# A change to a kernel

A Trainium2 kernel in Tile for eight cores. Each change is traced through the code before it is run; then its result is given, and at the end why.

## The inputs

From the reference program:

~~~python
kernel_name = 'mk_seq_postln_d1_jaxref_r8_8f351b'
~~~

The reference program's inputs, by name, type and shape, before any split over the cores:

~~~text
L0_attn_x: bfloat16 [8, 512, 128]
L0_attn_Wq: bfloat16 [128, 1024]
L0_attn_Wk: bfloat16 [128, 1024]
L0_attn_Wv: bfloat16 [128, 1024]
L0_attn_Wo: bfloat16 [1024, 128]
L0_attn_null_k: bfloat16 [1, 16, 1, 64]
L0_attn_null_v: bfloat16 [1, 16, 1, 64]
L0_attn_logit_scale: bfloat16 [16]
L0_ffn_wg: bfloat16 [32, 128]
L0_ffn_w1: bfloat16 [32, 128, 128]
L0_ffn_w2: bfloat16 [32, 128, 128]
L0_ffn_w3: bfloat16 [32, 128, 128]
L0_ffn_sw1: bfloat16 [128, 128]
L0_ffn_sw2: bfloat16 [128, 128]
L0_ffn_sw3: bfloat16 [128, 128]
~~~

## The kernel

This version passes the check below. Lines that stand in the diff are not repeated here, as marked.

~~~python
# ... lines 1 to 5 stand in the diff
BF16 = mybir.dt.bfloat16
ACT = mybir.ActivationFunctionType
ALU = mybir.AluOpType
AX = mybir.AxisListType
T, C, H, D = 512, 128, 16, 64
# ... lines 11 to 21 stand in the diff
    nc = tc.nc
    x_d = ins["L0_attn_x"]
    out_d = outs[0]
    with contextlib.ExitStack() as es:
        cp = es.enter_context(tc.sbuf_pool(name="const", bufs=1))
# ... lines 27 to 347 stand in the diff
~~~

## The check

Each version is built for the chip and then run in the instruction-level simulator with its race detector on. The run must end, and the outputs must be finite and agree with the reference within bounds. A version can fail by a data race, a semaphore race, a deadlock, NaN or inf, wrong values, a read of memory that it has not written, or a refusal by the build. The simulator fills memory that was never written with NaN and refuses most reads of bytes that still belong to an earlier tile. Tile gives a tile its slot at its first write; tiles of one tag take their slots in the order in which the code first writes them, while other ready work may be reordered; a deadlock over slots is found when the kernel is built.

## Change 1, to the kernel above

~~~diff
--- before.py
+++ after.py
@@ -1,5 +1,4 @@
 import contextlib
-import math
 import concourse.bass as bass
 from concourse import mybir
 F32 = mybir.dt.float32
@@ -11,11 +10,12 @@
 NT = 4
 E, K, G = 32, 4, 8
 CAP = 640
-SHIFT = 50.0
+SHIFT = 55.0
 EPS = 1e-5
-GROUPS = [list(range(0, 6)), list(range(6, 12)), list(range(12, 16))]
-OFF = [0, 512, 896, 1152]
 RG = [list(range(8))]
+OFFA = [0, 256]
+OFFB = [384, 640, 896, 1152]
+ORDER = ["A0", "B0", "A1", "B1", "A2", "A3", "B2", "A4", "A5", "B3", "A6", "A7", "B4", "B5", "B6", "B7"]
 def input_shard_spec():
     return {"L0_attn_x": (("core_a", "core_b", "hbm"), None, None)}
 def kernel(tc, ins, outs):
@@ -27,321 +27,452 @@
         wk = es.enter_context(tc.sbuf_pool(name="work", bufs=2))
         at_es = contextlib.ExitStack()
         at = at_es.enter_context(tc.sbuf_pool(name="att", bufs=1))
-        x_sb = cp.tile([128, NT, C], BF16, name="x_sb")
-        nc.sync.dma_start(out=x_sb[:], in_=x_d[0].rearrange("(i p) c -> p i c", p=128))
-        ls16 = cp.tile([128, H], BF16, name="ls16")
-        nc.scalar.dma_start(out=ls16[:], in_=ins["L0_attn_logit_scale"][:].unsqueeze(0).to_broadcast([128, H]))
+        pa = es.enter_context(tc.psum_pool(name="pa", bufs=2))
+        x_sb = at.tile([128, NT, C], BF16, name="x_sb")
         wq = at.tile([128, H, D], BF16, name="wq")
         wkk = at.tile([128, H * D], BF16, name="wkk")
         wv = at.tile([128, H * D], BF16, name="wv")
         wqf = wq[:].rearrange("p h d -> p (h d)")
-        nc.scalar.dma_start(out=wqf, in_=ins["L0_attn_Wq"][:, :])
-        nc.sync.dma_start(out=wkk[:], in_=ins["L0_attn_Wk"][:, :])
-        nc.sync.dma_start(out=wv[:], in_=ins["L0_attn_Wv"][:, :])
+        ls16 = at.tile([128, H], BF16, name="ls16")
         nkb = at.tile([128, H, D], BF16, name="nkb")
-        nc.scalar.dma_start(out=nkb[:], in_=ins["L0_attn_null_k"][0, :, 0, :].unsqueeze(0).to_broadcast([128, H, D]))
         nv_raw = at.tile([16, H, 65], BF16, name="nv_raw")
-        nc.vector.memset(nv_raw[:], 1.0)
-        nc.scalar.dma_start(out=nv_raw[:, :, 0:64],
-                            in_=ins["L0_attn_null_v"][0, :, 0, :].unsqueeze(0).to_broadcast([16, H, D]))
         wo = at.tile([128, 8, C], BF16, name="wo")
-        nc.scalar.dma_start(out=wo[:], in_=ins["L0_attn_Wo"].rearrange("(k p) c -> p k c", p=128))
-        wg_n = cp.tile([32, C], BF16, name="wg_n")
-        nc.scalar.dma_start(out=wg_n[:], in_=ins["L0_ffn_wg"][:, :])
+        wg_n = at.tile([32, C], BF16, name="wg_n")
         w1 = cp.tile([128, E + 1, 128], BF16, name="w1")
         w3 = cp.tile([128, E + 1, 128], BF16, name="w3")
         w2 = cp.tile([128, E + 1, 128], BF16, name="w2")
+        z1 = cp.tile([128, 1], F32, name="z1")
+        z2 = cp.tile([128, 1], F32, name="z2")
+        nc.vector.memset(z1[:], 0.0)
+        nc.sync.dma_start(out=x_sb[:], in_=x_d[0].rearrange("(i p) c -> p i c", p=128))
+        nc.scalar.dma_start(out=wqf[:, 0:256], in_=ins["L0_attn_Wq"][:, 0:256])
+        nc.sync.dma_start(out=wkk[:, 0:256], in_=ins["L0_attn_Wk"][:, 0:256])
+        nc.scalar.dma_start(out=ls16[:], in_=ins["L0_attn_logit_scale"][:].unsqueeze(0).to_broadcast([128, H]))
+        nc.sync.dma_start(out=wv[:], in_=ins["L0_attn_Wv"][:, :])
+        nc.scalar.dma_start(out=wqf[:, 256:1024], in_=ins["L0_attn_Wq"][:, 256:1024])
+        nc.sync.dma_start(out=wkk[:, 256:1024], in_=ins["L0_attn_Wk"][:, 256:1024])
+        nc.scalar.dma_start(out=nkb[:], in_=ins["L0_attn_null_k"][0, :, 0, :].unsqueeze(0).to_broadcast([128, H, D]))
+        nc.gpsimd.memset(nv_raw[:, :, 64:65], 1.0)
+        nc.sync.dma_start(out=nv_raw[:, :, 0:64],
+                          in_=ins["L0_attn_null_v"][0, :, 0, :].unsqueeze(0).to_broadcast([16, H, D]))
+        nc.scalar.activation(z2[:], z1[:], ACT.Exp)
+        nc.sync.dma_start(out=wo[:], in_=ins["L0_attn_Wo"].rearrange("(k p) c -> p k c", p=128))
+        nc.sync.dma_start(out=wg_n[:], in_=ins["L0_ffn_wg"][:, :])
+        for c0 in range(0, E, 8):
+            for (w, nm) in ((w1, "L0_ffn_w1"), (w3, "L0_ffn_w3")):
+                nc.sync.dma_start(out=w[:, c0:c0 + 8, :], in_=ins[nm][c0:c0 + 8].rearrange("e d h -> d e h"))
         for (w, sh) in ((w1, "L0_ffn_sw1"), (w3, "L0_ffn_sw3"), (w2, "L0_ffn_sw2")):
             nc.sync.dma_start(out=w[:, E, :], in_=ins[sh][:, :])
         for c0 in range(0, E, 8):
-            for (w, nm) in ((w1, "L0_ffn_w1"), (w3, "L0_ffn_w3"), (w2, "L0_ffn_w2")):
-                nc.sync.dma_start(out=w[:, c0:c0 + 8, :], in_=ins[nm][c0:c0 + 8].rearrange("e d h -> d e h"))
+            nc.sync.dma_start(out=w2[:, c0:c0 + 8, :], in_=ins["L0_ffn_w2"][c0:c0 + 8].rearrange("e d h -> d e h"))
         ones = cp.tile([128, 128], BF16, name="ones")
         nc.gpsimd.memset(ones[:], 1.0)
         ident = cp.tile([128, 128], BF16, name="ident")
         nc.gpsimd.affine_select(out=ident[:], in_=ones[:], compare_op=ALU.is_equal, fill=0.0, base=0,
                                 pattern=[[-1, 128]], channel_multiplier=1)
-        qs = cp.tile([128, 8], F32, name="qs")
-        lsv = ls16[:].rearrange("p (j two) -> p two j", two=2)
-        nc.gpsimd.tensor_copy(qs[0:64, :], lsv[0:64, 0, :])
-        nc.gpsimd.tensor_copy(qs[64:128, :], lsv[64:128, 1, :])
-        nc.scalar.activation(qs[:], qs[:], ACT.Exp)
-        qs16 = cp.tile([128, H], F32, name="qs16")
-        nc.scalar.activation(qs16[:], ls16[:], ACT.Exp)
-        wnp = at.tile([128, H, D], F32, name="wnp")
-        nc.gpsimd.tensor_tensor(wnp[:], wq[:], nkb[:], ALU.mult)
+        vaug = at.tile([128, NT, H, 65], BF16, name="vaug")
+        nc.vector.memset(vaug[:, :, :, 64:65], 1.0)
         nvbd = at.tile([128, H, 65], BF16, name="nvbd")
         nc.vector.memset(nvbd[:], 0.0)
         wnb = at.tile([128, 2, 128], BF16, name="wnb")
         nc.vector.memset(wnb[:], 0.0)
-        vaug = at.tile([128, NT, H, 65], BF16, name="vaug")
-        nc.vector.memset(vaug[:, :, :, 64:65], 1.0)
+        qs = at.tile([128, 8, 2], F32, name="qs")
+        qs16 = at.tile([128, H], F32, name="qs16")
+        nc.vector.memset(qs[:], 1.0)
+        nc.scalar.activation(qs16[:], ls16[:], ACT.Exp)
+        qv = qs16[:].rearrange("p (j two) -> p two j", two=2)
+        nc.vector.tensor_scalar(qs[0:64, :, 0], qv[0:64, 0, :], 0.125, None, ALU.mult)
+        nc.vector.tensor_scalar(qs[64:128, :, 0], qv[64:128, 1, :], 0.125, None, ALU.mult)
+        wnp = at.tile([128, H, D], F32, name="wnp")
+        nc.gpsimd.tensor_tensor(wnp[:], wq[:], nkb[:], ALU.mult)
+        nc.gpsimd.tensor_tensor(wnp[:, :, 0:32], wnp[:, :, 0:32], wnp[:, :, 32:64], ALU.add)
         nc.gpsimd.affine_select(out=nvbd[0:16], in_=nv_raw[:], compare_op=ALU.is_equal, fill=0.0, base=0,
                                 pattern=[[-1, H], [0, 65]], channel_multiplier=1)
         upper = cp.tile([128, 128], BF16, name="upper")
-        nc.gpsimd.affine_select(out=upper[:], in_=ones[:], compare_op=ALU.is_ge, fill=0.0, base=0,
-                                pattern=[[1, 128]], channel_multiplier=-1)
-        rt = cp.tile([128, 8, 8], F32, name="rt")
-        nc.gpsimd.memset(rt[:], 1.0)
-        nc.gpsimd.affine_select(out=rt[:], in_=rt[:], compare_op=ALU.is_gt, fill=0.0, base=0,
-                                pattern=[[1, 8], [-1, 8]], channel_multiplier=0)
+        identf = cp.tile([128, 128], F32, name="identf")
         half = cp.tile([128, 4], F32, name="half")
-        nc.gpsimd.memset(half[:], -0.5)
         epst = cp.tile([128, 1], F32, name="epst")
-        nc.gpsimd.memset(epst[:], EPS)
-        pid = nc.vector.partition_id()
+        rmask = cp.tile([128, 128], F32, name="rmask")
+        rt = cp.tile([128, 8], F32, name="rt")
+        def late_consts():
+            nc.gpsimd.affine_select(out=upper[:], in_=ones[:], compare_op=ALU.is_ge, fill=0.0, base=0,
+                                    pattern=[[1, 128]], channel_multiplier=-1)
+            nc.gpsimd.tensor_copy(identf[:], ident[:])
+            nc.gpsimd.memset(half[:], -0.5)
+            nc.gpsimd.memset(epst[:], EPS)
+            nc.gpsimd.memset(rt[:], 1.0 / 16.0)
+            nc.gpsimd.affine_select(out=rt[:], in_=rt[:], compare_op=ALU.is_gt, fill=0.0, base=0,
+                                    pattern=[[16, 8]], channel_multiplier=-1)
+            pid = nc.vector.partition_id()
+            nc.vector.tensor_copy(rmask[:], rt[:, bass.ds(pid, 1)].to_broadcast([128, 128]))
         xT = at.tile([128, T], BF16, name="xT")
-        qT = at.tile([128, 8, T], BF16, name="qT")
-        kT = at.tile([128, 8, T], BF16, name="kT")
+        qk = at.tile([128, 8, 2, T], BF16, name="qk")
         pT = at.tile([128, 8, 2, 1280], BF16, name="pT")
         pnull = at.tile([128, T], BF16, name="pnull")
-        rl = at.tile([128, NT, H], F32, name="rl")
-        yn = at.tile([128, NT, H, D], BF16, name="yn")
-        yT = at.tile([128, NT, 8, 128], BF16, name="yT")
+        rl = at.tile([128, 8, NT, 2], F32, name="rl")
+        yn = at.tile([128, 8, NT, 2, D], BF16, name="yn")
+        yT = at.tile([128, 8, T], BF16, name="yT")
         xr = at.tile([128, NT, C], F32, name="xr")
         x1 = at.tile([128, NT, C], F32, name="x1")
-        x1b = at.tile([128, NT, 2, C], BF16, name="x1b")
-        x1T = cp.tile([128, 2, T], BF16, name="x1T")
-        wgT = cp.tile([128, E], BF16, name="wgT")
-        with tc.psum_pool(name="pa", bufs=2) as pa:
-            ps = pa.tile([128, T], BF16, name="ps_xT", tag="y")
-            for i in range(NT):
-                nc.tensor.transpose(ps[:, i * 128:(i + 1) * 128], x_sb[:, i, :], ident[:])
-            nc.vector.tensor_copy(xT[:], ps[:])
-            def proj(p):
-                q = pa.tile([128, T], F32, name="pq", tag="pj")
-                nc.tensor.matmul(q[:], wqf[:, p * 128:(p + 1) * 128], xT[:], start=True, stop=True)
-                nc.vector.tensor_scalar(qT[:, p, :], q[:], qs[:, p:p + 1], 0.125, ALU.mult, ALU.mult)
-                k = pa.tile([128, T], F32, name="pk", tag="pj")
-                nc.tensor.matmul(k[:], wkk[:, p * 128:(p + 1) * 128], xT[:], start=True, stop=True)
-                nc.vector.tensor_copy(kT[:, p, :], k[:])
-            def vproj(i):
-                for hf in range(2):
-                    v = pa.tile([128, T], F32, name="pv", tag="pj")
-                    nc.tensor.matmul(v[:], xT[:, i * 128:(i + 1) * 128], wv[:, hf * 512:(hf + 1) * 512],
-                                     start=True, stop=True)
-                    nc.vector.tensor_copy(vaug[:, i, hf * 8:hf * 8 + 8, 0:64], v[:].rearrange("p (h d) -> p h d", d=64))
-            def scores(p):
-                for blk in ((0,), (1,), (2, 3)):
-                    sc = pa.tile([128, 2, T], F32, name="sc", tag="sc")
-                    o = 0
-                    for j in blk:
-                        n = T - 128 * j
-                        for hh in range(2):
-                            r = slice(64 * hh, 64 * hh + 64)
-                            nc.tensor.matmul(sc[:, hh, o:o + n], kT[r, p, j * 128:(j + 1) * 128], qT[r, p, j * 128:T],
-                                             start=True, stop=True)
-                        o += n
-                    nc.scalar.activation(pT[:, p, :, OFF[blk[0]]:OFF[blk[0]] + o], sc[:, :, 0:o], ACT.Exp, bias=-SHIFT)
-                    for j in blk:
-                        dv = pT[:, p, :, OFF[j]:OFF[j] + 128]
+        x1b = cp.tile([128, 2, T], BF16, name="x1b")
+        x1f = cp.tile([128, T], F32, name="x1f")
+        wgT = cp.tile([128, E], F32, name="wgT")
+        ps = pa.tile([128, T], BF16, name="ps_xT", tag="y")
+        for i in range(NT):
+            nc.tensor.transpose(ps[:, i * 128:(i + 1) * 128], x_sb[:, i, :], ident[:])
+        nc.vector.tensor_copy(xT[:], ps[:])
+        def proj(p):
+            q = pa.tile([128, 2, T], F32, name="pq", tag="pj", bufs=1)
+            nc.tensor.matmul(q[:, 0, :], wqf[:, p * 128:(p + 1) * 128], xT[:], start=True, stop=True)
+            nc.tensor.matmul(q[:, 1, :], wkk[:, p * 128:(p + 1) * 128], xT[:], start=True, stop=True)
+            nc.vector.tensor_tensor(qk[:, p, :, :], q[:], qs[:, p, :].unsqueeze(2).to_broadcast([128, 2, T]), ALU.mult)
+        def vproj(i, eng=None):
+            v = pa.tile([128, 2, T], F32, name="pv", tag="pj", bufs=1)
+            for hf in range(2):
+                nc.tensor.matmul(v[:, hf, :], xT[:, i * 128:(i + 1) * 128], wv[:, hf * 512:(hf + 1) * 512],
+                                 start=True, stop=True)
+            dst = vaug[:, i, :, 0:64]
+            src = v[:].rearrange("p f (h d) -> p (f h) d", d=64)
+            if eng == "act":
+                nc.scalar.copy(dst, src)
+            else:
+                nc.vector.tensor_copy(dst, src)
+        def scores(u):
+            p = int(u[1])
+            if u[0] == "A":
+                ops = [[(0, 0, 256, 0), (1, 128, 256, 256)]]
+            else:
+                ops = [[(0, 256, 512, 384), (1, 256, 512, 640)], [(2, 256, 512, 896), (3, 384, 512, 1152)]]
+            for blocks in ops:
+                sc = pa.tile([128, 2, T], F32, name="sc", tag="sc")
+                o = 0
+                for (j, t0, t1, off) in blocks:
+                    for hh in range(2):
+                        r = slice(64 * hh, 64 * hh + 64)
+                        nc.tensor.matmul(sc[:, hh, o:o + t1 - t0], qk[r, p, 1, j * 128:(j + 1) * 128], qk[r, p, 0, t0:t1],
+                                         start=True, stop=True)
+                    o += t1 - t0
+                off0 = blocks[0][3]
+                nc.scalar.activation(pT[:, p, :, off0:off0 + o], sc[:, :, 0:o], ACT.Exp, bias=-SHIFT)
+                for (j, t0, t1, off) in blocks:
+                    if t0 == j * 128:
+                        dv = pT[:, p, :, off:off + 128]
                         nc.gpsimd.affine_select(out=dv, in_=dv, compare_op=ALU.is_ge, fill=0.0, base=0,
                                                 pattern=[[0, 2], [1, 128]], channel_multiplier=-1)
-            def av(gi, i):
-                g = GROUPS[gi]
-                ng = len(g)
-                yp = pa.tile([128, 6, 65], F32, name="yp", tag="y")
-                for a, h in enumerate(g):
+        def blk(p, hh, j, i):
+            if i < 2:
+                o = OFFA[j] + (i * 128 - (0, 128)[j])
+            else:
+                o = OFFB[j] + (i * 128 - (256, 256, 256, 384)[j])
+            return pT[:, p, hh, o:o + 128]
+        def av(u):
+            p = int(u[1])
+            i0 = 0 if u[0] == "A" else 2
+            yp = pa.tile([128, 2, 2, 65], F32, name="yp", tag="y")
+            first = True
+            for ii in range(2):
+                i = i0 + ii
+                for hh in range(2):
                     for j in range(i + 1):
-                        o = OFF[j] + (i - j) * 128
-                        nc.tensor.matmul(yp[:, a, :], pT[:, h // 2, h % 2, o:o + 128], vaug[:, j, h, :],
-                                         start=(a == 0 and j == 0), stop=False, skip_group_check=True)
-                nc.tensor.matmul(yp[:, 0:ng, :], pnull[:, i * 128:(i + 1) * 128], nvbd[:, g[0]:g[0] + ng, :],
+                        nc.tensor.matmul(yp[:, ii, hh, :], blk(p, hh, j, i), vaug[:, j, 2 * p + hh, :],
+                                         start=first, stop=False, skip_group_check=True)
+                        first = False
+                nc.tensor.matmul(yp[:, ii, :, :], pnull[:, i * 128:(i + 1) * 128], nvbd[:, 2 * p:2 * p + 2, :],
                                  start=False, stop=True, skip_group_check=True)
-                r = rl[:, i, g[0]:g[0] + ng].unsqueeze(2)
-                nc.vector.reciprocal(r, yp[:, 0:ng, 64:65])
-                nc.vector.tensor_tensor(yn[:, i, g[0]:g[0] + ng, :], yp[:, 0:ng, 0:64], r.to_broadcast([128, ng, 64]), ALU.mult)
-            def null_key():
-                wn = at.tile([128, H], F32, name="wn")
-                nc.vector.reduce_sum(wn[:], wnp[:], axis=AX.X)
-                nc.vector.scalar_tensor_tensor(wn[:], wn[:], 0.125, qs16[:], ALU.mult, ALU.mult)
-                nc.vector.tensor_copy(wnb[:, 0, 0:H], wn[:])
-                nc.vector.tensor_tensor(wnb[:, 1, 0:H], wn[:], wnb[:, 0, 0:H], ALU.subtract)
-                np_ = pa.tile([128, T], F32, name="np_", tag="y")
-                for q in range(2):
-                    nc.tensor.matmul(np_[:], wnb[:, q, :], xT[:], start=(q == 0), stop=(q == 1))
-                nc.scalar.activation(pnull[:], np_[:], ACT.Exp, bias=-SHIFT)
-            proj(0)
-            proj(1)
+            r = rl[:, p, i0:i0 + 2, :].unsqueeze(3)
+            nc.vector.reciprocal(r, yp[:, :, :, 64:65])
+            nc.vector.tensor_tensor(yn[:, p, i0:i0 + 2, :, :], yp[:, :, :, 0:64], r.to_broadcast([128, 2, 2, 64]), ALU.mult)
+        def tr(u, eng="act"):
+            p = int(u[1])
+            i0 = 0 if u[0] == "A" else 2
+            tp = pa.tile([128, 2, 128], BF16, name="tp", tag="y")
+            for ii in range(2):
+                nc.tensor.transpose(tp[:, ii, :], yn[:, p, i0 + ii, :, :], ident[:])
+            dst = yT[:, p, i0 * 128:(i0 + 2) * 128]
+            src = tp[:].rearrange("p a b -> p (a b)")
+            if eng == "act":
+                nc.scalar.copy(dst, src)
+            else:
+                nc.vector.tensor_copy(dst, src)
+        def wo_mm(ao, hf, p, first):
+            for ii in range(2):
+                i = 2 * hf + ii
+                nc.tensor.matmul(ao[:, ii, :], yT[:, p, i * 128:(i + 1) * 128], wo[:, p, :],
+                                 start=(first and ii == 0), stop=(p == 7), skip_group_check=True)
+        def ln1(hf, ao):
+            s2 = slice(2 * hf, 2 * hf + 2)
+            nc.vector.tensor_tensor(xr[:, s2, :], ao, x_sb[:, s2, :], ALU.add)
+            st = wk.tile([128, 2, 6], F32, name="st", tag="st")
+            mv = wk.tile([128, 2, 2], F32, name="mv", tag="mv")
+            rs = wk.tile([128, 2], F32, name="rs", tag="rs")
+            for ii in range(2):
+                nc.vector.bn_stats(st[:, ii, :], xr[:, 2 * hf + ii, :])
+            for ii in range(2):
+                nc.vector.bn_aggr(mv[:, ii, :], st[:, ii, :])
+            nc.vector.tensor_scalar(rs[:], mv[:, :, 1], EPS, None, ALU.add)
+            nc.gpsimd.tensor_tensor(rs[:], rs[:], half[:, 0:2], ALU.pow)
+            for ii in range(2):
+                nc.vector.tensor_scalar(x1[:, 2 * hf + ii, :], xr[:, 2 * hf + ii, :], mv[:, ii, 0:1], rs[:, ii:ii + 1],
+                                        ALU.subtract, ALU.mult)
+            xp = pa.tile([128, 2, 128], F32, name="xp", tag="y")
+            for ii in range(2):
+                nc.tensor.transpose(xp[:, ii, :], x1[:, 2 * hf + ii, :], identf[:])
+            hs = slice(hf * 256, hf * 256 + 256)
+            xpf = xp[:].rearrange("p a b -> p (a b)")
+            nc.scalar.copy(x1b[:, 0, hs], xpf)
+            nc.vector.tensor_copy(x1f[:, hs], xpf)
+            nc.gpsimd.tensor_tensor(x1b[:, 1, hs], x1f[:, hs], x1b[:, 0, hs], ALU.subtract)
+        def null_key():
+            wn = at.tile([128, H], F32, name="wn")
+            nc.vector.reduce_sum(wn[:], wnp[:, :, 0:32], axis=AX.X)
+            nc.vector.scalar_tensor_tensor(wn[:], wn[:], 0.125, qs16[:], ALU.mult, ALU.mult)
+            nc.vector.tensor_copy(wnb[:, 0, 0:H], wn[:])
+            nc.vector.tensor_tensor(wnb[:, 1, 0:H], wn[:], wnb[:, 0, 0:H], ALU.subtract)
+            np_ = pa.tile([128, T], F32, name="np_", tag="y")
+            for q in range(2):
+                nc.tensor.matmul(np_[:], wnb[:, q, :], xT[:], start=(q == 0), stop=(q == 1))
+            nc.scalar.activation(pnull[:], np_[:], ACT.Exp, bias=-SHIFT)
+        proj(0)
+        pend_y, pend_x = [], []
+        nproj, nv = 1, 0
+        aob = None
+        trd, wob = set(), [0]
+        def flush_x():
+            for w_ in pend_x:
+                tr(w_)
+                trd.add(w_)
+            pend_x.clear()
+        def wo_b():
             for p in range(8):
-                scores(p)
-                if p + 2 < 8:
-                    proj(p + 2)
-                if p < 4:
-                    vproj(p)
-                if p == 2:
-                    null_key()
-                if p == 3:
-                    av(0, 0)
-                    av(0, 1)
-                if p == 4:
-                    av(0, 2)
-                    av(0, 3)
-                if p == 6:
-                    av(1, 0)
-                    av(1, 1)
-                if p == 7:
-                    av(1, 2)
-                    av(1, 3)
-            wps = pa.tile([128, E], BF16, name="wps", tag="pj")
-            nc.tensor.transpose(wps[:], wg_n[:], ident[0:32, 0:32])
-            nc.vector.tensor_copy(wgT[:], wps[:])
-            for i in range(NT):
-                av(2, i)
-                tp = pa.tile([128, 8, 128], BF16, name="tp", tag="sc")
-                for kk in range(8):
-                    nc.tensor.transpose(tp[:, kk, :], yn[:, i, 2 * kk:2 * kk + 2, :], ident[:])
-                nc.scalar.copy(yT[:, i, :, :], tp[:])
-                ao = pa.tile([128, C], F32, name="ao", tag="pj")
-                for kk in range(8):
-                    nc.tensor.matmul(ao[:], yT[:, i, kk, :], wo[:, kk, :], start=(kk == 0), stop=(kk == 7))
-                nc.vector.tensor_tensor(xr[:, i, :], ao[:], x_sb[:, i, :], ALU.add)
-                st = wk.tile([128, 6], F32, name="st", tag="st")
-                mv = wk.tile([128, 2], F32, name="mv", tag="mv")
-                rs = wk.tile([128, 1], F32, name="rs", tag="rs")
-                nc.vector.bn_stats(st[:], xr[:, i, :])
-                nc.vector.bn_aggr(mv[:], st[:])
-                nc.vector.tensor_scalar(rs[:], mv[:, 1:2], EPS, None, ALU.add)
-                nc.gpsimd.tensor_tensor(rs[:], rs[:], half[:, 0:1], ALU.pow)
-                nc.vector.tensor_scalar(x1[:, i, :], xr[:, i, :], mv[:, 0:1], rs[:], ALU.subtract, ALU.mult)
-                nc.scalar.copy(x1b[:, i, 0, :], x1[:, i, :])
-                nc.vector.tensor_tensor(x1b[:, i, 1, :], x1[:, i, :], x1b[:, i, 0, :], ALU.subtract)
-                xp = pa.tile([128, 2, 128], BF16, name="xp", tag="pj")
-                for q in range(2):
-                    nc.tensor.transpose(xp[:, q, :], x1b[:, i, q, :], ident[:])
-                nc.scalar.copy(x1T[:, :, i * 128:(i + 1) * 128], xp[:])
+                if f"B{p}" in trd and p == wob[0]:
+                    wo_mm(aob, 1, p, p == 0)
+                    wob[0] += 1
+        def step():
+            w_ = pend_y.pop(0)
+            flush_x()
+            pend_x.append(w_)
+            av(w_)
+        for n, u in enumerate(ORDER):
+            scores(u)
+            while nproj < 8 and any(int(w[1]) >= nproj for w in ORDER[n + 1:n + 3]):
+                proj(nproj)
+                nproj += 1
+            if n < 4:
+                vproj(nv, "act" if n < 1 else None)
+                nv += 1
+            if n == 2:
+                null_key()
+            if n == 4:
+                late_consts()
+            pend_y.append(u)
+            if n >= 3:
+                step()
+                if len(pend_y) > 2:
+                    step()
+            if nproj == 8 and n >= 10 and aob is None:
+                aot = pa.tile([128, 2, T], F32, name="ao_b", tag="pj", bufs=1)
+                aob = aot[:, 0, 0:256].rearrange("p (a c) -> p a c", a=2)
+            if aob is not None:
+                wo_b()
+            if "A7" in trd and wob[0] >= 0 and "lnA" not in trd:
+                trd.add("lnA")
+                wps = pa.tile([128, E], BF16, name="wps", tag="y")
+                nc.tensor.transpose(wps[:], wg_n[:], ident[0:32, 0:32])
+                nc.vector.tensor_copy(wgT[:], wps[:])
+                ao_a = pa.tile([128, 2, C], F32, name="ao_a", tag="y")
+                for p in range(8):
+                    wo_mm(ao_a, 0, p, p == 0)
+                ln1(0, ao_a[:])
+        assert nproj == 8 and nv == 4 and "lnA" in trd
+        with tc.high_priority():
+            while pend_y:
+                step()
+                wo_b()
+            flush_x()
+            wo_b()
+            assert wob[0] == 8
+            ln1(1, aob)
+        gm = cp.tile([128, NT, G], F32, name="gm")
+        gs = cp.tile([128, NT, 8], F32, name="gs")
+        pen = cp.tile([128, NT, G], F32, name="pen")
+        ex = cp.tile([128, NT, E], F32, name="ex")
+        ex2 = cp.tile([128, NT, E], F32, name="ex2")
+        mk = cp.tile([128, NT, E], F32, name="mk")
+        ms = cp.tile([128, NT, 8], F32, name="ms")
+        sel = cp.tile([128, NT, E], BF16, name="sel")
+        zz = cp.tile([128, NT], F32, name="zz")
+        gt = cp.tile([128, NT, E], F32, name="gt")
+        s4 = cp.tile([128, NT], F32, name="s4")
+        lgs = {}
+        def gate_sel(hf):
+            s2 = slice(2 * hf, 2 * hf + 2)
+            lg = pa.tile([128, 2, E], F32, name="lg_ps", tag="y")
+            for ii in range(2):
+                i = 2 * hf + ii
+                nc.tensor.matmul(lg[:, ii, :], x1f[:, i * 128:(i + 1) * 128], wgT[:], start=True, stop=True)
+            nc.vector.tensor_reduce(gm[:, s2, :], lg[:].rearrange("p i (g m) -> p i g m", m=4), AX.X, ALU.max)
+            for ii in range(2):
+                nc.vector.max(gs[:, 2 * hf + ii, :], gm[:, 2 * hf + ii, :])
+            for ii in range(2):
+                i = 2 * hf + ii
+                nc.vector.tensor_scalar(pen[:, i, :], gm[:, i, :], gs[:, i, 3:4], -1e30, ALU.is_lt, ALU.mult)
+            nc.vector.tensor_tensor(mk[:, s2, :].rearrange("p i (g m) -> p (i g) m", m=4),
+                                    lg[:].rearrange("p i (g m) -> p (i g) m", m=4),
+                                    pen[:, s2, :].rearrange("p i g -> p (i g)").unsqueeze(2).to_broadcast([128, 2 * G, 4]), ALU.add)
+            for ii in range(2):
+                nc.vector.max(ms[:, 2 * hf + ii, :], mk[:, 2 * hf + ii, :])
+            nc.vector.tensor_tensor(sel[:, s2, :], mk[:, s2, :], ms[:, s2, 3:4].to_broadcast([128, 2, E]), ALU.is_ge)
+            nc.vector.tensor_tensor(ex[:, s2, :], lg[:], gs[:, s2, 0:1].to_broadcast([128, 2, E]), ALU.subtract)
+        def gate_w(hf):
+            s2 = slice(2 * hf, 2 * hf + 2)
+            nc.scalar.activation(ex[:, s2, :], ex[:, s2, :], ACT.Tanh, scale=0.5)
+            nc.vector.tensor_scalar(ex2[:, s2, :], ex[:, s2, :], -1.0, 1.0, ALU.mult, ALU.add)
+            nc.vector.reciprocal(ex2[:, s2, :], ex2[:, s2, :])
+            nc.vector.scalar_tensor_tensor(ex[:, s2, :], ex[:, s2, :], 1.0, ex2[:, s2, :], ALU.add, ALU.mult)
+            nc.vector.reduce_sum(zz[:, s2], ex[:, s2, :], axis=AX.X)
+            nc.vector.tensor_tensor(gt[:, s2, :], ex[:, s2, :], sel[:, s2, :], ALU.mult)
+            nc.vector.reduce_sum(s4[:, s2], gt[:, s2, :], axis=AX.X)
+            nc.vector.scalar_tensor_tensor(s4[:, s2], zz[:, s2], 1e-9, s4[:, s2], ALU.mult, ALU.add)
+            nc.vector.reciprocal(s4[:, s2], s4[:, s2])
+            nc.vector.tensor_tensor(gt[:, s2, :], gt[:, s2, :], s4[:, s2].unsqueeze(2).to_broadcast([128, 2, E]), ALU.mult)
         at_es.close()
         mo = es.enter_context(tc.sbuf_pool(name="moe", bufs=1, reuse_waits="tile"))
         gall = mo.tile([128, E, T], BF16, name="gall")
         gdr = nc.dram_tensor("gate_rows", [E, T], BF16)
         mine = [mo.tile([128, 2 * C], BF16, name=f"mine{q}") for q in range(2)]
         every = [mo.tile([128, 8, 2 * C], BF16, name=f"every{q}") for q in range(2)]
-        with tc.psum_pool(name="pb", bufs=1, reuse_waits="tile") as pb, tc.sbuf_pool(name="ub", bufs=4, reuse_waits="tile") as ub:
-            hps = {}
-            us = {}
-            order = [E] + list(range(E))
-            def up(n):
-                e = order[n]
-                hp = pb.tile([128, 2, T], F32, name="hp", tag="hp", bufs=3)
-                nc.tensor.matmul(hp[:, 0, :], w1[:, e, :], x1T[:, 0, :], start=True, stop=True)
-                nc.tensor.matmul(hp[:, 1, :], w3[:, e, :], x1T[:, 0, :], start=True, stop=True)
-                s = ub.tile([128, T], BF16, name="s", tag="s", bufs=4)
-                nc.scalar.activation(s[:], hp[:, 0, :], ACT.Silu)
-                u = ub.tile([128, T], BF16, name="u", tag="u", bufs=22)
+        ub = es.enter_context(tc.sbuf_pool(name="ub", bufs=4, reuse_waits="tile"))
+        us = {}
+        ntile = [0]
+        def hp_tile():
+            n = ntile[0] % 3
+            ntile[0] += 1
+            if n == 2:
+                return pa.tile([128, 2, T], F32, name="hpj", tag="pj", bufs=1)
+            return pa.tile([128, 2, T], F32, name="hsc", tag="sc")
+        def parts(un):
+            kind, c = un
+            if kind == "S":
+                return [(E, 0, 512, 0)]
+            t0 = 0 if kind == "A" else 256
+            return [(2 * c, t0, 256, 0), (2 * c + 1, t0, 256, 256)]
+        def up(un, pool_u=False):
+            hp = hp_tile()
+            for w_, (q, w) in enumerate(((0, w1), (1, w3))):
+                for (e, t0, n, o) in parts(un):
+                    nc.tensor.matmul(hp[:, q, o:o + n], w[:, e, :], x1b[:, 0, t0:t0 + n], start=True, stop=True)
+            s = ub.tile([128, T], BF16, name="s", tag="s", bufs=4)
+            nc.scalar.activation(s[:], hp[:, 0, :], ACT.Silu)
+            u = ub.tile([128, T], BF16, name="u", tag="u", bufs=26)
+            if pool_u:
+                h3 = ub.tile([128, T], BF16, name="h3", tag="h3", bufs=3)
+                nc.scalar.copy(h3[:], hp[:, 1, :])
+                nc.gpsimd.tensor_tensor(u[:], s[:], h3[:], ALU.mult)
+            else:
                 nc.vector.tensor_tensor(u[:], s[:], hp[:, 1, :], ALU.mult)
-                us[n] = u
-            def gate():
-                lg = pb.tile([128, NT, E], F32, name="lg_ps", tag="hp", bufs=3)
-                for i in range(NT):
-                    for q in range(2):
-                        nc.tensor.matmul(lg[:, i, :], x1T[:, q, i * 128:(i + 1) * 128], wgT[:], start=(q == 0), stop=(q == 1))
-                gm = cp.tile([128, NT, G], F32, name="gm")
-                nc.vector.tensor_reduce(gm[:], lg[:].rearrange("p i (g m) -> p i g m", m=4), AX.X, ALU.max)
-                gs = cp.tile([128, NT, 8], F32, name="gs")
-                for i in range(NT):
-                    nc.vector.max(gs[:, i, :], gm[:, i, :])
-                pen = cp.tile([128, NT, G], F32, name="pen")
-                nc.vector.tensor_tensor(pen[:], gm[:], gs[:, :, 3:4].to_broadcast([128, NT, G]), ALU.is_ge)
-                ex = cp.tile([128, NT, E], F32, name="ex")
-                nc.vector.tensor_tensor(ex[:], lg[:], gs[:, :, 0:1].to_broadcast([128, NT, E]), ALU.subtract)
-                nc.scalar.activation(ex[:], ex[:], ACT.Exp)
-                nc.vector.tensor_scalar(pen[:], pen[:], 1.0, 1e30, ALU.subtract, ALU.mult)
-                mk = cp.tile([128, NT, E], F32, name="mk")
-                nc.vector.tensor_tensor(mk[:].rearrange("p i (g m) -> p (i g) m", m=4), lg[:].rearrange("p i (g m) -> p (i g) m", m=4),
-                                        pen[:].rearrange("p i g -> p (i g)").unsqueeze(2).to_broadcast([128, NT * G, 4]), ALU.add)
-                ms = cp.tile([128, NT, 8], F32, name="ms")
-                for i in range(NT):
-                    nc.vector.max(ms[:, i, :], mk[:, i, :])
-                sel = cp.tile([128, NT, E], BF16, name="sel")
-                nc.vector.tensor_tensor(sel[:], mk[:], ms[:, :, 3:4].to_broadcast([128, NT, E]), ALU.is_ge)
-                cnt_ps = pb.tile([128, E], F32, name="cnt_ps", tag="sm")
-                for i in range(NT):
-                    nc.tensor.matmul(cnt_ps[:], ones[:], sel[:, i, :], start=(i == 0), stop=(i == 3))
-                cnt = cp.tile([128, E], F32, name="cnt")
-                nc.vector.tensor_copy(cnt[:], cnt_ps[:])
-                allc = cp.tile([128, 8, E], F32, name="allc")
-                with tc.collective(replica_groups=RG, shared_outs=[allc[:]], sems=1) as cc:
-                    inc = cc.remote_dma_broadcast_einops(allc[:], cnt[:], remote_sem=cc.sems[0], repeat="R p f -> S p R f")
-                    cc.wait_inc(cc.sems[0], inc, acquire=[allc[:]])
-                zz = cp.tile([128, NT], F32, name="zz")
-                nc.vector.reduce_sum(zz[:], ex[:], axis=AX.X)
-                gt = cp.tile([128, NT, E], F32, name="gt")
-                nc.vector.tensor_tensor(gt[:], ex[:], sel[:], ALU.mult)
-                s4 = cp.tile([128, NT], F32, name="s4")
-                nc.vector.reduce_sum(s4[:], gt[:], axis=AX.X)
-                nc.vector.scalar_tensor_tensor(s4[:], zz[:], 1e-9, s4[:], ALU.mult, ALU.add)
-                nc.vector.reciprocal(s4[:], s4[:])
-                nc.vector.tensor_tensor(gt[:], gt[:], s4[:].unsqueeze(2).to_broadcast([128, NT, E]), ALU.mult)
-                cum = pb.tile([128, NT, E], F32, name="cum", tag="sm")
-                for i in range(NT):
-                    nc.tensor.matmul(cum[:, i, :], upper[:], sel[:, i, :], start=True, stop=(i == 0))
-                    for q in range(i):
-                        nc.tensor.matmul(cum[:, i, :], ones[:], sel[:, q, :], start=False, stop=(q == i - 1))
-                tmp = cp.tile([128, 8, E], F32, name="tmp")
-                nc.vector.tensor_tensor(tmp[:], allc[:],
-                                        rt[:, bass.ds(pid, 1), :].rearrange("p o r -> p (o r)").unsqueeze(2).to_broadcast([128, 8, E]), ALU.mult)
-                base = cp.tile([128, E], F32, name="base")
-                nc.vector.reduce_sum(base[:], tmp[:].rearrange("p r e -> p e r"), axis=AX.X)
-                nc.vector.tensor_scalar(base[:], base[:], -1.0, float(CAP), ALU.mult, ALU.add)
-                kp = cp.tile([128, NT, E], F32, name="kp")
-                nc.vector.tensor_tensor(kp[:], cum[:], base[:].unsqueeze(1).to_broadcast([128, NT, E]), ALU.is_le)
-                gb = cp.tile([128, NT, E], BF16, name="gb")
-                nc.vector.tensor_tensor(gb[:], gt[:], kp[:], ALU.mult)
-                gT_ps = pb.tile([32, T], BF16, name="gT_ps", tag="sm")
-                for i in range(NT):
-                    nc.tensor.transpose(gT_ps[:, i * 128:(i + 1) * 128], gb[:, i, :], ident[:])
-                gT = cp.tile([32, T], BF16, name="gT")
-                nc.vector.tensor_copy(gT[:], gT_ps[:])
-                nc.sync.dma_start(out=gdr[:, :], in_=gT[:])
-                for c0 in range(0, E, 4):
-                    nc.sync.dma_start(out=gall[:, c0:c0 + 4, :], in_=gdr[c0:c0 + 4, :].unsqueeze(0).to_broadcast([128, 4, T]))
-            gate()
-            yacc = pb.tile([128, NT, C], F32, name="yacc")
-            x1v = x1T[:].rearrange("c q (p i) -> c q i p", i=4)
+            us[un] = u
+        with tc.high_priority():
+            gate_sel(0)
+            gate_sel(1)
+            cnt_ps = pa.tile([16, E], F32, name="cnt_ps", tag="y")
             for i in range(NT):
-                for q in range(2):
-                    nc.tensor.matmul(yacc[:, i, :], x1v[:, q, i, :], ident[:], start=(i == 0 and q == 0), stop=False,
-                                     skip_group_check=True)
-            def down(n):
-                e = order[n]
-                u = us.pop(n)
-                if e < E:
-                    v = ub.tile([128, T], BF16, name="v", tag="v", bufs=6)
-                    eng = nc.vector if n % 5 in (1, 3) else nc.gpsimd
-                    eng.tensor_tensor(v[:], u[:], gall[:, e, :], ALU.mult)
-                else:
-                    v = u
-                vv = v[:].rearrange("h (p i) -> h i p", i=4)
-                for i in range(NT):
-                    nc.tensor.matmul(yacc[:, i, :], vv[:, i, :], w2[:, e, :], start=False, stop=(n == E), skip_group_check=True)
-            dn = 0
-            LAG0 = 17
-            for n in range(E + 1):
-                up(n)
-                if n >= LAG0:
-                    for _ in range(2):
-                        if dn < n - 1:
-                            down(dn)
-                            dn += 1
-            while dn <= E:
-                down(dn)
-                dn += 1
-            st2 = cp.tile([128, NT, 6], F32, name="st2")
-            mv2 = cp.tile([128, NT, 2], F32, name="mv2")
-            rs2 = cp.tile([128, NT], F32, name="rs2")
+                nc.tensor.matmul(cnt_ps[:], ones[:, 0:16], sel[:, i, :], start=(i == 0), stop=(i == 3))
+            cnt = cp.tile([128, E], F32, name="cnt")
+            nc.vector.tensor_copy(cnt[0:16, :], cnt_ps[:])
+            allc = cp.tile([128, E], F32, name="allc")
+            with tc.collective(replica_groups=RG, shared_outs=[allc[:]], sems=1) as cc:
+                inc = cc.remote_dma_broadcast_einops(allc[:], cnt[0:16, :], remote_sem=cc.sems[0], repeat="R p f -> S (R p) f")
+                cc.wait_inc(cc.sems[0], inc, acquire=[allc[:]])
+            gate_w(0)
+            gate_w(1)
+            cum = pa.tile([128, NT, E], F32, name="cum", tag="y")
             for i in range(NT):
+                nc.tensor.matmul(cum[:, i, :], upper[:], sel[:, i, :], start=(i == 0), stop=False, skip_group_check=True)
+                for q in range(i):
+                    nc.tensor.matmul(cum[:, i, :], ones[:], sel[:, q, :], start=False, stop=False, skip_group_check=True)
+            nc.tensor.matmul(cum[:], rmask[:], allc[:].unsqueeze(1).to_broadcast([128, NT, E]), start=False, stop=True,
+                             skip_group_check=True)
+            gb = cp.tile([128, NT, E], BF16, name="gb")
+            nc.vector.scalar_tensor_tensor(gb[:], cum[:], float(CAP), gt[:], ALU.is_le, ALU.mult)
+            gT_ps = pa.tile([32, T], BF16, name="gT_ps", tag="y")
+            for i in range(NT):
+                nc.tensor.transpose(gT_ps[:, i * 128:(i + 1) * 128], gb[:, i, :], ident[:])
+            gT = cp.tile([32, T], BF16, name="gT")
+            nc.vector.tensor_copy(gT[:], gT_ps[:])
+            nc.sync.dma_start(out=gdr[:, :], in_=gT[:])
+            for hs in (slice(0, 256), slice(256, 512)):
+                for c0 in range(0, E, 8):
+                    nc.sync.dma_start(out=gall[:, c0:c0 + 8, hs],
+                                      in_=gdr[c0:c0 + 8, hs].unsqueeze(0).to_broadcast([128, 8, 256]))
+        units = [("A", c) for c in range(16)] + [("S", 0)] + [("B", c) for c in range(16)]
+        yacc = None
+        dcount = [0]
+        def down(un, pool_v):
+            u = us.pop(un)
+            kind, c = un
+            if kind == "S":
+                v = u
+            else:
+                v = ub.tile([128, T], BF16, name="v", tag="v", bufs=6)
+                t0 = 0 if kind == "A" else 256
+                eng = nc.gpsimd if pool_v else nc.vector
+                eng.tensor_tensor(v[:].rearrange("p (q t) -> p q t", q=2), u[:].rearrange("p (q t) -> p q t", q=2),
+                                  gall[:, 2 * c:2 * c + 2, t0:t0 + 256], ALU.mult)
+            last = un == ("A", 15) or un == ("B", 15)
+            for (e, t0, n, o) in parts(un):
+                for h0 in range(n // 256):
+                    hf = t0 // 256 + h0
+                    vv = v[:, o + h0 * 256:o + h0 * 256 + 256].rearrange("h (p i) -> h i p", i=2)
+                    for ii in range(2):
+                        nc.tensor.matmul(yacc[:, 2 * hf + ii, :], vv[:, ii, :], w2[:, e, :], start=False,
+                                         stop=(last and e % 2 == 1), skip_group_check=True)
+        ov = out_d.rearrange("r (h p i) c -> h p r (i c)", h=2, i=2)
+        st2 = cp.tile([128, NT, 6], F32, name="st2")
+        mv2 = cp.tile([128, NT, 2], F32, name="mv2")
+        rs2 = cp.tile([128, NT], F32, name="rs2")
+        def ln2(hf):
+            s2 = slice(2 * hf, 2 * hf + 2)
+            for i in (2 * hf, 2 * hf + 1):
                 nc.vector.bn_stats(st2[:, i, :], yacc[:, i, :])
+            for i in (2 * hf, 2 * hf + 1):
                 nc.vector.bn_aggr(mv2[:, i, :], st2[:, i, :])
-            nc.scalar.activation(rs2[:], mv2[:, :, 1], ACT.Sqrt, bias=epst[:])
-            nc.vector.reciprocal(rs2[:], rs2[:])
-            for i in range(NT):
-                nc.vector.tensor_scalar(mine[i // 2][:, (i % 2) * C:(i % 2 + 1) * C], yacc[:, i, :], mv2[:, i, 0:1], rs2[:, i:i + 1],
+            if hf == 0:
+                nc.vector.tensor_scalar(rs2[:, s2], mv2[:, s2, 1], EPS, None, ALU.add)
+                nc.gpsimd.tensor_tensor(rs2[:, s2], rs2[:, s2], half[:, 0:2], ALU.pow)
+            else:
+                nc.scalar.activation(rs2[:, s2], mv2[:, s2, 1], ACT.Sqrt, bias=epst[:])
+                nc.vector.reciprocal(rs2[:, s2], rs2[:, s2])
+            for i in (2 * hf, 2 * hf + 1):
+                nc.vector.tensor_scalar(mine[hf][:, (i % 2) * C:(i % 2 + 1) * C], yacc[:, i, :], mv2[:, i, 0:1], rs2[:, i:i + 1],
                                         ALU.subtract, ALU.mult)
-        ov = out_d.rearrange("r (p i) c -> p r (i c)", i=4)
-        with tc.collective(replica_groups=RG, shared_outs=[every[0][:], every[1][:]], sems=2) as cc:
-            incs = [cc.remote_dma_broadcast_einops(every[q][:], mine[q][:], remote_sem=cc.sems[q], repeat="R p f -> S p R f")
-                    for q in range(2)]
-            for q in range(2):
-                cc.wait_inc(cc.sems[q], incs[q], acquire=[every[q][:]])
-        for q in range(2):
-            (nc.sync if q == 0 else nc.scalar).dma_start(out=ov[:, :, q * 256:(q + 1) * 256], in_=every[q][:])
+            with tc.collective(replica_groups=RG, shared_outs=[every[hf][:]], sems=1) as cc:
+                inc = cc.remote_dma_broadcast_einops(every[hf][:], mine[hf][:], remote_sem=cc.sems[0], repeat="R p f -> S p R f")
+                cc.wait_inc(cc.sems[0], inc, acquire=[every[hf][:]])
+            nc.sync.dma_start(out=ov[hf], in_=every[hf][:])
+        LAG = 18
+        POOL_U = {0, 2, 4, 6, 8, 10}
+        dn = 0
+        for n, un in enumerate(units):
+            up(un, n in POOL_U)
+            if n == 12:
+                yacc = pa.tile([128, NT, C], F32, name="yacc", tag="y")
+                for hf in range(2):
+                    xv = x1b[:, :, hf * 256:hf * 256 + 256].rearrange("c q (p i) -> c q i p", i=2)
+                    for ii in range(2):
+                        for q in range(2):
+                            nc.tensor.matmul(yacc[:, 2 * hf + ii, :], xv[:, q, ii, :], ident[:],
+                                             start=(hf == 0 and ii == 0 and q == 0), stop=False, skip_group_check=True)
+                order_d = [("S", 0)] + [("A", c) for c in range(16)] + [("B", c) for c in range(16)]
+            if n >= LAG:
+                for _ in range(2):
+                    if dn < len(order_d) and order_d[dn] in us:
+                        down(order_d[dn], dn % 5 in (0, 2))
+                        dn += 1
+                        if dn == 17:
+                            ln2(0)
+        while dn < len(order_d):
+            down(order_d[dn], dn % 5 in (0, 2))
+            dn += 1
+            if dn == 17:
+                ln2(0)
+        ln2(1)
~~~

### Trace

1. Hunks in order.
 - Header: `math` import dropped, `SHIFT` 50 to 55, new `OFFA`, `OFFB`, `ORDER`.
 - Loads: `x_sb`, `ls16`, `wg_n` move to pool `at`; `wq`/`wkk` load in two column pieces; `nv_raw` gets a one-column memset beside its DMA; `z1`/`z2` warm the Exp table.
 - Constants: `qs` becomes [128,8,2]; `wnp` is folded in place; `identf`, `rmask` and a 2-D `rt` are filled in `late_consts`.
 - Attention: one PSUM pool `pa`, tags `y` (2), `pj` (1), `sc` (2); `qk`, `yn`, `yT` re-laid; units A/B split the query rows.
 - LayerNorm 1 in halves, fp32 transpose, `x1b`/`x1f`.
 - Gate: fp32 matmul, tanh form, counts on 16 partitions, base added on the PE.
 - MoE: units of two experts by half, `yacc` in tag `y`, two output collectives.

2. PSUM space. `y` holds tiles of at most one bank (`yacc` is 4*128*4 = 2048 B): 2 banks. `pj` [128,2,512] F32 is 2 banks, once. `sc` is 2 banks twice. The sum is 8, exactly the eight banks. SBUF: `at` is near 107 KB, constants near 36 KB, and `gall` 32 KB plus `ub` 39 KB follow after `at` closes, so no limit is near.

3. Load writers. `wqf[:, 0:256]` and `[:, 256:1024]` cover all 1024 columns, `wkk` likewise. `nv_raw[:, :, 64:65]` and `[:, :, 0:64]` cover 65. `w1`/`w3`/`w2` get 0..31 and index E. `x_sb` is last read in `ln1(1, aob)`, `wg_n` in the `wps` transpose; both stand before `at_es.close()`.

4. Scaling. `qs` is set to 1.0, then column 0 gets exp(ls)*0.125, with `qv[0:64, 0, :]` the even heads and `qv[64:128, 1, :]` the odd. The product with `q[:]` scales Q and leaves K. It has one PSUM input, which VectorE allows. The null key sums halves 0:32 after adding 32:64 into them, the same sum.

5. Block offsets. A: j=0 covers t 0..256 at 0, j=1 covers 128..256 at 256..384. B: 384, 640, 896, and j=3 at 1152..1280, which is the end of `pT`. `blk` for i=1, j=1 gives 256; i=3, j=2 gives 896+128; i=3, j=3 gives 1152. Does the mask hit the right blocks? `t0 == j * 128` holds for A j=0,1 and B j=2,3 only, the diagonals. In `sc`, o peaks at 512, so a bank is never crossed, and hh=0 and hh=1, which are different row tiles, write different banks.

6. Projection timing. `proj(0)` first; n=0 sees A1 and does 1; n=2 does 2; n=3 does 3; n=5 does 4; n=6 does 5; n=8 does 6; n=9 does 7. `scores("A7")` is at n=11, so each is ahead. `vproj` 0..3 end at n=3, before the first `step()`; `null_key` is at n=2.

7. `av` flags. The first matmul clears the bank's bits; the others have `start=False` and overwrite clear columns. The Trainium skill's PSUM page gives this as an accepted idiom for disjoint columns. The null matmul of ii comes after both heads wrote their columns, so it adds. `stop=True` at ii=0 has no effect on the bits by the same page.

8. Queue of pending units. n=3 takes A0 and B0, and from n=4 one each; at n=13 A7 is averaged, at n=14 transposed, so "lnA" runs at n=14 and the assertion closes. `pend_y` then holds B6, B7, and `flush_x` plus `wo_b` bring `wob[0]` to 8. `aot` takes `pj` at n>=10 with nproj 8; no later `proj` or `vproj` wants it, and the next user `hpj` comes after `ln1(1, aob)`. Within lnA, `wps`, `ao_a`, `xp` use two `y` slots: `wps` is released by its copy, so no slot cycle.

9. `ln1`. `half`, `identf` are filled at n==4, before n=14. The transpose is F32 in and F32 out. `x1b[:, 1]` is x1f minus its bf16 part, all in SBUF, legal for GpSimd.

10. Gate. `lg` takes fp32 operands on both sides, single-matmul groups, so the second `start=True` harms no partial sum. `pen` is (gm < 4th) * -1e30. `gate_w`: with t = tanh(x/2), (t+1)/(1-t) = e^x; x <= 0 gives a divisor between 1 and 2, so no inf.

11. Counts. `cnt[0:16]` goes to partitions 16R..16R+15 of `allc`, 8*16 = 128, all written. `rt` is 1/16 where 16r - p > 0, so ranks below r; sixteen copies over sixteen give the exact base. `cum` starts once at i=0; the other i find clear bits; the final matmul over all 128 columns adds. `is_le` CAP matches the old cum <= CAP - base. Whether the builder takes `S (R p) f` cannot be settled from the printed lines; the shapes agree.

12. MoE slots. `u` has 26: at n=18 there are 19 live in code order, then two leave per trip, so 26 is not met in that order. `order_d` is set at n=12 and first read at 18; ("S",0) is unit 16. n=26 reaches dn=17, all of A and S, then `ln2(0)`; three downs remain after n=32. `y` order is lg, lg, cnt_ps, cum, gT_ps, yacc, and nothing after `yacc` wants the tag.

13. Does `ln2(0)` read `yacc` while B downs write its bank? It is one tile, and Tile serializes same-bank accesses of two engines. `ln2(0)` reads i=0,1, complete with S and A15. Token order: `(p i)` with i=2 per half, and `ov` uses `(h p i)`: both give 256h+2p+i.

14. `SHIFT` 55. exp(-55) is about 1e-24, in bf16 range; a row would need every score, null included, below about -32 to lose its sum. The score range is not printed, so this stays a small risk.

15. Forecast. No certain fault is found. The riskiest new access is the bank-shared `yacc` read in `ln2(0)`, closed by bank tracking within the tile; next come the `(R p)` broadcast and the larger shift. A pass is expected.

Verdict before the run: it passes the check (chance of passing: 80 in 100).

### Result

The version passed the check.

## Why change 1 passed

A near version read memory that it had not written, or went out of bounds:

~~~text
concourse.bass_interp.WorkerFailure: Worker process crashed during simulation: 1 (exit code 1), 2 (exit code 1), 3 (exit code 1), 4 (exit code 1), 5 (exit code 1), 6 (exit code 1), 7 (exit code 1), 8 (exit code 1)
Worker 1 raised RuntimeError: Attempt to read data for sbuf tensor vaug_153 (id: 22) accessed memory that's partially uninitialized
(The other workers' errors are in this exception's `raised`, and on stderr.)
~~~

From that version to this one (the hunks that bear on the fault; 4 others are left out):

~~~diff
--- before.py
+++ after.py
@@ -242,5 +258,5 @@
                 proj(nproj)
                 nproj += 1
-            if n in (0, 1, 3, 5):
+            if n < 4:
                 vproj(nv, "act" if n < 1 else None)
                 nv += 1
@@ -251,11 +267,14 @@
             pend_y.append(u)
             if n >= 3:
-                for _ in range(2 if len(pend_y) > 3 else 1):
-                    w = pend_y.pop(0)
-                    for w2_ in pend_x:
-                        tr(w2_)
-                    pend_x = [w]
-                    av(w)
-            if n == 13:
+                step()
+                if len(pend_y) > 2:
+                    step()
+            if nproj == 8 and n >= 10 and aob is None:
+                aot = pa.tile([128, 2, T], F32, name="ao_b", tag="pj", bufs=1)
+                aob = aot[:, 0, 0:256].rearrange("p (a c) -> p a c", a=2)
+            if aob is not None:
+                wo_b()
+            if "A7" in trd and wob[0] >= 0 and "lnA" not in trd:
+                trd.add("lnA")
                 wps = pa.tile([128, E], BF16, name="wps", tag="y")
                 nc.tensor.transpose(wps[:], wg_n[:], ident[0:32, 0:32])
~~~

The easiest break was V-projection order. `av("B0")` runs for i=2 and 3, and at i=3 its loop `for j in range(i + 1)` reads `vaug[:, 3, ...]`, so all four `vproj` calls must stand before it. At n=3, `pend_y` holds A0, B0, A1, B1. The first `step()` takes A0; three remain, so `if len(pend_y) > 2` takes B0 in the same trip. `if n < 4: vproj(nv, ...)` comes earlier in that trip and has then written blocks 0 to 3.

The near version had `if n in (0, 1, 3, 5)`: by n=3 only blocks 0, 1 and 2 were projected. Its `range(2 if len(pend_y) > 3 else 1)` also took A0 and B0 at n=3, so `av("B0")` read block 3 two trips before `vproj(3)`. Only the 1.0 column 64 had been set, by the memset. This fits "vaug_153 ... partially uninitialized"; the message names the tensor but no instruction, but with the `ORDER` printed above B0 at i=3, j=3 is the only read of a block not yet projected, since n=4 takes only A1 and `vproj(3)` stands ahead of the reads of n=5.

The deciding rule is the checker's: a matmul's read of unwritten bytes, as of `vaug` here, is refused (stated in the check, shown by the message). Tile orders a read only behind writes the code issues earlier.

The trace in hindsight. The forecast was right. Step 6 decided it: "`vproj` 0..3 end at n=3, before the first `step()`", and step 8 counts that n=3 takes both A0 and B0; together they close the near version's fault. Step 15 ranked the `yacc` read as riskiest instead. Step 11 left the `S (R p) f` broadcast open, and step 14 the score range behind `SHIFT = 55.0`; the pass settles both for the build, the simulator and these inputs. On a chip: not run.

To carry over. When a software-pipelined loop moves producers or consumers between trips, list for the first consuming trip every block index it reads and check that each producer call stands earlier in program order, including when one trip consumes two units.
